# A change to a kernel

A Trainium2 kernel in raw Bass. Each change is traced through the code before it is run; then its result is given, and at the end why.

## The inputs

From the reference program:

~~~python
kernel_name = 'mk_decoder_preln_d1_seqx_r8_259a26'
~~~

The reference program's inputs, by name, type and shape:

~~~text
x: float32 [32, 64, 256]
ctx_2048: float32 [32, 64, 256]
L0_attn_Wq: float32 [256, 256]
L0_attn_Wk: float32 [256, 256]
L0_attn_Wv: float32 [256, 256]
L0_attn_Wo: float32 [256, 256]
L0_xattn_Wq: float32 [256, 256]
L0_xattn_bq: float32 [256]
L0_xattn_Wkv: float32 [256, 512]
L0_xattn_bkv: float32 [512]
L0_xattn_Wp: float32 [256, 256]
L0_xattn_bp: float32 [256]
L0_ffn_gate: float32 [8, 256]
L0_ffn_expert_bias: float32 [8]
L0_ffn_w1: float32 [8, 128, 256]
L0_ffn_w2: float32 [8, 256, 128]
L0_ffn_w3: float32 [8, 128, 256]
L0_ffn_shared_w1: float32 [128, 256]
L0_ffn_shared_w2: float32 [256, 128]
L0_ffn_shared_w3: float32 [128, 256]
~~~

## The kernel

This version passes the check below. Parts that the changes do not touch are left out, as marked.

~~~python
from contextlib import ExitStack
import numpy as np
import concourse.bass as bass
from concourse import mybir
F32 = mybir.dt.float32
BF16 = mybir.dt.bfloat16
F16 = mybir.dt.float16
U16 = mybir.dt.uint16
I32 = mybir.dt.int32
ALU = mybir.AluOpType
ACT = mybir.ActivationFunctionType
AX = mybir.AxisListType
P = 128
D = 256
C = D // P
# ... lines 16 to 18 left out
E = 8
EG = 4
# ... lines 21 to 26 left out
RING = 4
# ... lines 28 to 43 left out
    def exists(self):
        return 0 <= self.idx < T
    def count(self, n, extra=0):
        return self.idx * n + extra
    def due(self, n, extra=0):
        return self.idx * n + extra if self.idx * n + extra > 0 else None
# ... lines 50 to 54 left out
def layer_kernel(nc, a):
    with ExitStack() as ctx:
        def sb(name, shape, dt=F32):
            return ctx.enter_context(nc.sbuf_tensor(name, shape, dt))
        def sem(name):
            return ctx.enter_context(nc.semaphore(name))
        ident = sb("ident", [P, P])
        ident_bf = sb("ident_bf", [P, P], BF16)
# ... lines 63 to 68 left out
        earlier = sb("earlier", [P, E, E])
# ... lines 70 to 79 left out
        w_gate = sb("w_gate", [P, C, E])
        b_expert = sb("b_expert", [P, E])
# ... lines 82 to 84 left out
        w_1 = sb("w_1", [P, E, C, F], BF16)
        w_3 = sb("w_3", [P, E, C, F], BF16)
        w_2 = sb("w_2", [F, E, D], BF16)
# ... lines 88 to 107 left out
        w_stage = prob_t[:, 2:4].rearrange("p r a b -> p (r a b)").bitcast(F32).rearrange("p (e n) -> p e n", e=E)
# ... lines 109 to 123 left out
        normed = sb("normed", [P, 3, D])
        normed_t = sb("normed_t", [P, 3, C, P])
# ... lines 126 to 133 left out
        hs_exp = sb("hs_exp", [P, H, H])
        hs_sum = sb("hs_sum", [P, H])
        hs_inv = sb("hs_inv", [P, H])
        ho = sb("ho", [P, H, HD])
        ho_n = sb("ho_n", [P, H, HD])
        ho_t = sb("ho_t", [P, C, P])
        q_inv = sb("q_inv", [P, H])
        q_parts = sb("q_parts", [P, H, 4, HD], BF16)
        sum_inv = sb("sum_inv", [P, H])
        sum_wide = sb("sum_wide", [P, D])
        xo_raw = sb("xo_raw", [P, C, P])
        xo_t = sb("xo_t", [P, C, P])
        gate_exp = sb("gate_exp", [P, E])
        gate = sb("gate", [P, 3, E])
        ahead = sb("ahead", [P, E, E])
        beats = sb("beats", [P, E, E])
# ... lines 150 to 156 stand in the diff
        shared_h = sb("shared_h", [F, P])
        tanh = early[:, 0:2 * D].rearrange("p (e q) -> p e q", e=EG)
        expert_h = early[:, 2 * D:4 * D].bitcast(BF16).rearrange("p (e q) -> p e q", e=E)
        def heads(ap):
            return ap.rearrange("p (h d) -> p h d", h=H)
        def slot(h, i):
            return (h + i) % 2
        ps_score = ctx.enter_context(nc.psum_tensor("ps_score", [P, 2, 2, KEYS], F32))
        ps_pv = ctx.enter_context(nc.psum_tensor("ps_pv", [P, 512], F32))
        bank = {n: ctx.enter_context(nc.psum_tensor(f"ps_{n}", [P, 512], F32)) for n in (5, 6, 7)}
        q_max = bank[5][:, 0:H]
        q_float = heads(bank[6][:, D:2 * D])
        bank_bf = {n: bank[n][:, :].bitcast(BF16) for n in bank}
        qkv_loaded = sem("qkv_loaded")
        kv_loaded = sem("kv_loaded")
        cond_loaded = [sem(f"cond_loaded{i}") for i in range(T // 4)]
# ... lines 173 to 202 left out
        ln_done = [sem(f"ln_done{i}") for i in range(3)]
        ln_turned = [sem(f"ln_turned{i}") for i in range(3)]
        ln_kept = [sem(f"ln_kept{i}") for i in range(3)]
# ... lines 206 to 216 left out
        ho_kept = sem("ho_kept")
        ho_projected = sem("ho_projected")
        one_done = sem("one_done")
        xq_made = sem("xq_made")
        q_chain = sem("q_chain")
        q_turned = sem("q_turned")
        q_kept = sem("q_kept")
        rows_cleared = sem("rows_cleared")
        sum_inverted = sem("sum_inverted")
        sum_spread = sem("sum_spread")
        sum_turned = sem("sum_turned")
        xo_kept = sem("xo_kept")
        xo_done = sem("xo_done")
        xo_projected = sem("xo_projected")
        two_done = sem("two_done")
        gate_made = sem("gate_made")
# ... lines 233 to 240 stand in the diff
        hidden_made = sem("hidden_made")
        hidden_tanhed = sem("hidden_tanhed")
        hidden_chain = sem("hidden_chain")
        moe_made = sem("moe_made")
        out_done = sem("out_done")
        stored = sem("stored")
        settled = sem("settled")
        def over(ap, n):
            return ap.unsqueeze(2).to_broadcast([P, ap.shape[1], n])
        block = ctx.enter_context(nc.Block())
        @block.sync
        def _(sp):
            def load_x(t):
                if (due := (t + -1).due(1)) is not None:
                    sp.wait_ge(one_done, due)
                    sp.sem_inc(settled, 1)
# ... lines 257 to 259 left out
            for buf, name in ((ident, "ident"), (w_qkv, "w_qkv"), (rope_cos, "rope_cos"), (rope_sin, "rope_sin")):
# ... lines 261 to 275 left out
            def store(t):
                sp.wait_ge(out_done, t.count(1, 1))
                sp.sem_inc(settled, 1)
# ... lines 279 to 290 left out
        def _(pool):
# ... lines 292 to 296 left out
            def ln_scale(kind, t):
                pool.wait_ge(ln_stat[kind], t.count(2, 2))
                pool.sem_inc(settled, 1)
                if (due := t.due(1)) is not None:
                    pool.wait_ge(ln_done[kind], due)
                    pool.sem_inc(settled, 1)
                pool.tensor_scalar(var_eps[:, kind:kind + 1], mean_var[:, kind, 1:2], EPS, None, ALU.add
                    ).then_inc(ln_scaled[kind], 1)
                pool.wait_ge(ln_scaled[kind], t.count(3, 1))
                pool.sem_inc(settled, 1)
                pool.tensor_tensor(rstd[:, kind:kind + 1], var_eps[:, kind:kind + 1], minus_half[:],
                                   ALU.pow).then_inc(ln_scaled[kind], 1)
                pool.wait_ge(ln_scaled[kind], t.count(3, 2))
                pool.sem_inc(settled, 1)
                pool.tensor_scalar(shift[:, kind:kind + 1], mean_var[:, kind, 0:1],
                                   rstd[:, kind:kind + 1], -1.0, ALU.mult, ALU.mult
                    ).then_inc(ln_scaled[kind], 1)
            def shift_scores(t):
                pool.wait_ge(hs_shift, t.count(2, 1))
                pool.sem_inc(settled, 1)
                pool.tensor_tensor(hs[:], hs[:], over(hs_max[:], H), ALU.subtract).then_inc(hs_shift, 1)
            def norm_ho(t):
                pool.wait_ge(reduced, t.count(4, 4))
                pool.sem_inc(settled, 1)
                pool.wait_ge(hs_summed, t.count(2, 2))
                pool.sem_inc(settled, 1)
                if (due := t.due(1)) is not None:
                    pool.wait_ge(ho_turned, due)
                    pool.sem_inc(settled, 1)
                pool.tensor_tensor(ho_n[:], ho[:], over(hs_inv[:], HD), ALU.mult).then_inc(ho_done, 1)
            def spread_sums(t):
                pool.wait_ge(sum_inverted, t.count(1, 1))
                pool.sem_inc(settled, 1)
                if (due := t.due(1)) is not None:
                    pool.wait_ge(sum_turned, due)
                    pool.sem_inc(settled, 1)
                for c in range(C):
                    of = sum_inv[:, 2 * G * c:2 * G * c + 2 * G].rearrange("p (j g) -> p g j", j=2)
                    pool.tensor_copy(sum_wide[:, P * c:P * c + P].rearrange("p (g j d) -> p g j d", g=G, j=2),
                                     of.unsqueeze(3).to_broadcast([P, G, 2, HD])).then_inc(sum_spread, 1)
# ... lines 337 to 346 stand in the diff
                pool.tensor_scalar(gate_exp[:], gate_exp[:], 1.0, None, ALU.add).then_inc(gate_chain, 1)
                pool.wait_ge(gate_chain, t.count(13, 1))
                pool.sem_inc(settled, 1)
                pool.tensor_tensor(sig, gate_exp[:], minus_one[:].to_broadcast([P, E]), ALU.pow).then_inc(gate_chain, 1)
                pool.wait_ge(gate_chain, t.count(13, 2))
                pool.sem_inc(settled, 1)
                pool.tensor_tensor(biased, sig, b_expert[:], ALU.add).then_inc(gate_chain, 1)
                pool.wait_ge(gate_chain, t.count(13, 3))
                pool.sem_inc(settled, 1)
                pool.tensor_tensor(ahead[:], others, mine, ALU.subtract).then_inc(gate_chain, 1)
                pool.wait_ge(gate_chain, t.count(13, 4))
                pool.sem_inc(settled, 1)
                pool.tensor_scalar(ties[:], ahead[:], 0.0, None, ALU.is_equal).then_inc(gate_chain, 1)
                pool.tensor_scalar(beats[:], ahead[:], 0.0, None, ALU.is_gt).then_inc(gate_chain, 1)
                pool.wait_ge(gate_chain, t.count(13, 6))
                pool.sem_inc(settled, 1)
                pool.tensor_tensor(ties[:], ties[:], earlier[:], ALU.mult).then_inc(gate_chain, 1)
                pool.wait_ge(gate_chain, t.count(13, 7))
                pool.sem_inc(settled, 1)
                pool.tensor_tensor(beats[:], beats[:], ties[:], ALU.add).then_inc(gate_chain, 1)
                pool.wait_ge(gate_chain, t.count(13, 8))
                pool.sem_inc(settled, 1)
                pool.tensor_tensor(ties[:, :, 0:4], beats[:, :, 0:4], beats[:, :, 4:8], ALU.add
                    ).then_inc(gate_chain, 1)
                pool.wait_ge(gate_chain, t.count(13, 9))
                pool.sem_inc(settled, 1)
                pool.tensor_tensor(ties[:, :, 4:6], ties[:, :, 0:2], ties[:, :, 2:4], ALU.add
                    ).then_inc(gate_chain, 1)
                pool.wait_ge(gate_chain, t.count(13, 10))
                pool.sem_inc(settled, 1)
                pool.tensor_tensor(rank, ties[:, :, 4], ties[:, :, 5], ALU.add).then_inc(gate_chain, 1)
                pool.wait_ge(gate_chain, t.count(13, 11))
                pool.sem_inc(settled, 1)
                pool.tensor_scalar(rank, rank, 2.0, None, ALU.is_lt).then_inc(gate_chain, 1)
# ... lines 381 to 386 stand in the diff
                if (due := t.due(8)) is not None:
                    pool.wait_ge(multiplied, due)
                    pool.sem_inc(settled, 1)
                sw, out = qk[:].rearrange("p h (i j) -> p h i j", j=2), qk_sin[:].rearrange("p h (i j) -> p h i j", j=2)
                sn = rope_sin[:].rearrange("p (i j) -> p i j", j=2).unsqueeze(1).to_broadcast([P, 2 * H, HD // 2, 2])
                for j in range(2):
                    pool.tensor_tensor(out[:, :, :, j], sw[:, :, :, 1 - j], sn[:, :, :, j], ALU.mult
                        ).then_inc(rope_done, 1)
                pool.tensor_tensor(qk_rot[:], qk[:], rope_cos[:].unsqueeze(1).to_broadcast([P, 2 * H, HD]),
                                   ALU.mult).then_inc(rope_done, 1)
                pool.wait_ge(rope_done, t.count(4, 3))
                pool.sem_inc(settled, 1)
                pool.tensor_tensor(qk_rot[:], qk_rot[:], qk_sin[:], ALU.add).then_inc(rope_done, 1)
            def multiply(i, t, a_, b_):
                if (due := t.due(16, FOLDED[i - 2] - (16 if i < 2 else 0))) is not None:
                    pool.wait_ge(fold_done, due)
                    pool.sem_inc(settled, 1)
                pool.tensor_tensor(product[:, i % 2], a_, b_, ALU.mult).then_inc(multiplied, 1)
            def fold(i, t):
                r = i % 2
                pool.wait_ge(multiplied, t.count(8, i + 1))
                pool.sem_inc(settled, 1)
                if (due := t.due(4, i // 2)) is not None:
                    pool.wait_ge(reduced, due)
                    pool.sem_inc(settled, 1)
                pool.tensor_tensor(folded[:, r], product[:, r, :, :, 0:HD // 2], product[:, r, :, :, HD // 2:HD],
                                   ALU.add).then_inc(fold_done, 1)
            def fold_more(i, t):
                r = i % 2
                pool.wait_ge(fold_done, t.count(16, FOLDED[i]))
                pool.sem_inc(settled, 1)
                pool.tensor_tensor(folded[:, r, :, :, 0:HD // 4], folded[:, r, :, :, 0:HD // 4],
                                   folded[:, r, :, :, HD // 4:HD // 2], ALU.add).then_inc(fold_done, 1)
            def score_products(j, t):
                if j == 0:
                    pool.wait_ge(rope_done, t.count(4, 4))
                    pool.sem_inc(settled, 1)
                q = qk_rot[:, 0:H, :].rearrange("p (g j) d -> p g j d", g=G)[:, :, j, :]
                k = qk_rot[:, H:2 * H, :]
                multiply(j, t, q.unsqueeze(2).to_broadcast([P, G, H, HD]),
                         k.unsqueeze(1).to_broadcast([P, G, H, HD]))
            def value_products(j, t):
                if j == 0:
                    pool.wait_ge(hs_exped, t.count(1, 1))
                    pool.sem_inc(settled, 1)
                    pool.wait_ge(qkv_kept, t.count(2, 2))
                    pool.sem_inc(settled, 1)
                pr = hs_exp[:, G * j:G * j + G, :]
                multiply(G + j, t, pr.unsqueeze(2).to_broadcast([P, G, HD, H]),
                         v_tok[:].unsqueeze(1).to_broadcast([P, G, HD, H]))
            def body(t):
# ... lines 438 to 457 left out
                if m.exists():
                    ln_scale(2, m)
                if a.exists():
                    fold(0, a)
                    fold(1, a)
                    fold_more(0, a)
                if n.exists():
                    ln_scale(1, n)
                if a.exists():
                    fold_more(1, a)
                    score_products(2, a)
                    score_products(3, a)
                if m.exists():
                    choose(m)
                if a.exists():
                    fold(2, a)
# ... lines 474 to 479 stand in the diff
                    value_products(1, a)
                    fold(G, a)
                    fold(G + 1, a)
                    fold_more(G, a)
                    fold_more(G + 1, a)
            def all_scores(t):
                for j in range(0, G, 2):
                    score_products(j, t)
                    score_products(j + 1, t)
                    for i in (j, j + 1):
                        fold(i, t)
                    for i in (j, j + 1):
                        fold_more(i, t)
            first, second = Tile(0), Tile(1)
            ln_scale(0, first)
            pool.wait_ge(qkv_loaded, 16 * 4)
# ... lines 496 to 527 left out
        def _(act):
            act.wait_ge(qkv_loaded, 16 * 4)
            act.copy(ident_bf[:], ident[:]).then_inc(ident_cast, 1)
            act.copy(ident_f16[:], ident[:]).then_inc(ident_cast, 1)
            def keep_keys(t):
                act.wait_ge(k_turned, t + 1)
                act.copy(keys[:, :, P * t:P * t + P], ps_pv[:, :].bitcast(BF16).rearrange("p (a q) -> p a q", a=H // 2)
                         ).then_inc(keys_ready, 1)
            def high_part_of_keys(u):
# ... lines 537 to 542 left out
                act.copy(k_parts[:, r, :, :, 0, :].rearrange("p a h d -> p (a h) d"), k_deq[:, r]
                         ).then_inc(k_high, 1)
            def middle_part_of_keys(u):
                r = u % 2
                act.wait_ge(k_rested, u + 1)
                act.copy(k_parts[:, r, :, :, 1, :].rearrange("p a h d -> p (a h) d"), k_rest[:, r]
# ... lines 549 to 563 left out
                if 1 <= u <= T // 2:
                    middle_part_of_keys(u - 1)
            def keep_values(w):
                act.wait_ge(v_turned, w + 1)
                act.copy(values[:, 4 * w:4 * w + 4, :, 0::2, :].rearrange("p a g j d -> p (a g) j d"),
                         ps_score[:, w // 2, w % 2, :].bitcast(F16).rearrange("p (g j d) -> p g j d", j=2, d=HD)
                         ).then_inc(values_ready, 1)
            def ln_apply(kind, x, t):
                act.wait_ge(ln_scaled[kind], t.count(3, 3))
                if kind > 0:
                    act.wait_ge((one_done, two_done)[kind - 1], t.count(1, 1))
                if (due := t.due(1)) is not None:
                    act.wait_ge(ln_turned[kind], due)
                act.activation(normed[:, kind, :], x, ACT.Identity, bias=shift[:, kind:kind + 1],
                               scale=rstd[:, kind:kind + 1]).then_inc(ln_done[kind], 1)
            def ln_keep(kind, t):
# ... lines 580 to 585 stand in the diff
                if i == 0:
                    if (due := t.due(4)) is not None:
                        act.wait_ge(rope_done, due)
                    act.copy(qk[:].rearrange("p h d -> p (h d)"), bank[6][:, :]).then_inc(qkv_kept, 1)
                else:
                    if (due := t.due(8)) is not None:
                        act.wait_ge(multiplied, due)
                    act.copy(v_tok[:].rearrange("p d h -> p h d"), heads(bank[7][:, 0:D])).then_inc(qkv_kept, 1)
            def head_exp(t):
                act.wait_ge(hs_shift, t.count(2, 2))
                if (due := t.due(2)) is not None:
                    act.wait_ge(hs_summed, due)
                if (due := t.due(8)) is not None:
                    act.wait_ge(multiplied, due)
                act.activation(hs_exp[:], hs[:], ACT.Exp, scale=HD ** -0.5).then_inc(hs_exped, 1)
            def keep_ho(t):
# ... lines 602 to 604 left out
                act.copy(ho_t[:].rearrange("p c q -> p (c q)"), bank[5][:, 0:D]).then_inc(ho_kept, 1)
            def keep_queries(t):
# ... lines 607 to 611 left out
                for j in range(2):
                    rows = slice(P // 2 * j, P // 2 * j + P // 2)
                    act.copy(queries[rows, t.par, :, j, :], bank_bf[5][rows, :].rearrange("p (a q) -> p a q", q=P)
                             ).then_inc(q_kept, 1)
            def exp_head(h, t):
# ... lines 617 to 625 left out
                act.activation(prob[:, s, :].bitcast(U16), score[:, s, :], ACT.Exp,
                               bias=exp_bias[:, s:s + 1], scale=-1.0,
                               accum_out=prob_sum[:, t.par, h:h + 1]).then_inc(prob_ready, 1)
            def keep_turned(h, t):
# ... lines 630 to 636 left out
                act.copy(prob_t[:, h % RING].rearrange("p k q -> p (k q)").bitcast(I32),
                         ps_score[:, slot(h + TURN, 2)].rearrange("p b k -> p (b k)").bitcast(I32)
                         ).then_inc(turn_kept, 1)
            def keep_xo(t):
# ... lines 641 to 643 left out
                act.copy(xo_raw[:].rearrange("p c q -> p (c q)"), ps_pv[:, 0:D]).then_inc(xo_kept, 1)
            def keep_one(t):
                act.wait_ge(ln_stat[1], t.count(2, 1))
                if (due := (t + -1).due(1)) is not None:
                    act.wait_ge(xo_projected, due)
                act.copy(x_one[:, t.par, :], bank[7][:, 0:D]).then_inc(one_done, 1)
            def keep_two(t):
                act.wait_ge(ln_stat[2], t.count(2, 1))
                if (due := t.due(1)) is not None:
                    act.wait_ge(out_done, due)
                act.copy(x_two[:], bank[6][:, 0:D]).then_inc(two_done, 1)
            def gate_exponentials(t):
                act.wait_ge(gate_made, t.count(1, 1))
                if (due := t.due(13, -11)) is not None:
                    act.wait_ge(gate_chain, due)
                act.activation(gate_exp[:], bank[5][:, 0:E], ACT.Exp, scale=-1.0).then_inc(gate_exped, 1)
            def shared_tanhs(t):
                act.wait_ge(shared_made, t.count(1, 1))
# ... lines 662 to 681 stand in the diff
                    act.wait_ge(hidden_chain, due)
                act.activation(tanh[:].rearrange("p e q -> p (e q)"), bank[(5, 7)[i]][:, :], ACT.Tanh, scale=0.5
                               ).then_inc(hidden_tanhed, 1)
            def body(t):
                a, n, m, o = t + 2, t + 1, t + -1, t + -2
                late = 2 if t.starts() else 0
                behind = late // 2
                for h in range(H):
                    if o.exists() and h == 1:
                        hidden_tanh(1, o)
                    if m.exists() and h == 15:
                        hidden_tanh(0, m)
                    if t.starts() and h == 2:
                        head_exp(n)
                    if a.exists():
                        if h == 1 + behind:
# ... lines 698 to 707 left out
                        keep_two(m)
                    if n.exists() and h == 7 + late:
                        keep_ho(n)
                    if n.exists() and h == 8 + late:
                        keep_one(n)
                    if m.exists():
                        if h == 8:
                            ln_apply(2, x_two[:], m)
                        if h == 9:
                            ln_keep(2, m)
                        if h == 10:
                            gate_exponentials(m)
                    if n.exists():
                        if h == 10 + late:
                            ln_apply(1, x_one[:, n.par, :], n)
                        if h == 11 + late:
# ... lines 724 to 739 stand in the diff
                        keep_turned(H + h - TURN, m)
                    if t.exists():
                        exp_head(h, t)
            first, second = Tile(0), Tile(1)
            ln_apply(0, x_in[:, 0, :], first)
            ln_keep(0, first)
            keep_qkv(0, first)
            keep_qkv(1, first)
            act.wait_ge(kv_loaded, 16 * 3)
            for u in range(T // 2 + 2):
                if u == 4:
                    head_exp(first)
                if u == 7:
                    ln_apply(0, x_in[:, 1, :], second)
                if u == 8:
                    ln_keep(0, second)
# ... lines 756 to 770 left out
        def _(dve):
            def quantise_keys(u):
# ... lines 773 to 779 left out
                dve.tensor_scalar(k_scale[:], k_max[:], 1.0 / 127.0, FLOOR, ALU.mult, ALU.max
# ... lines 781 to 784 left out
                dve.tensor_tensor(k_int[:], kp, over(k_inv[:], HD), ALU.mult).then_inc(k_chain, 1)
# ... lines 786 to 791 left out
                dve.tensor_tensor(k_deq[:, r], k_int[:], over(k_scale[:], HD), ALU.mult
# ... lines 793 to 819 left out
            def scale_values():
                dve.wait_ge(w_loaded, 16 * 11)
                dve.wait_ge(v_chain, 2)
                dve.tensor_scalar(v_scale[:], v_max[:], 1.0 / 127.0, FLOOR, ALU.mult, ALU.max).then_inc(v_chain, 1)
# ... lines 824 to 826 left out
                for c in range(C):
                    dve.tensor_scalar(v_t[:, c, :], v_t[:, c, :], v_inv[:, c:c + 1], MAGIC, ALU.mult, ALU.add
                                      ).then_inc(v_chain, 1)
            def round_values():
# ... lines 831 to 833 left out
                for c in range(C):
                    dve.tensor_scalar(w_p[:, c, :], w_p[:, c, :], v_scale[:, c:c + 1], 1.0 / UNIT, ALU.mult, ALU.mult
# ... lines 836 to 841 left out
            def ln_gather(kind, x, t):
                if (due := t.due(3)) is not None:
                    dve.wait_ge(ln_scaled[kind], due)
                dve.bn_stats(stats[:, kind, :], x).then_inc(ln_stat[kind], 1)
            def ln_combine(kind, t):
                dve.wait_ge(ln_stat[kind], t.count(2, 1))
                dve.sem_inc(settled, 1)
                dve.bn_aggr(mean_var[:, kind, :], stats[:, kind, :]).then_inc(ln_stat[kind], 1)
# ... lines 850 to 874 left out
            def largest_query(t):
                dve.wait_ge(xq_made, t.count(1, 1))
                dve.tensor_reduce(q_max, heads(bank[6][:, 0:D]), AX.X, ALU.max, apply_absolute_value=True
                                  ).then_inc(q_chain, 1)
            def quantise_queries(t):
# ... lines 880 to 882 left out
                dve.tensor_scalar(q_neg[:, t.par, :], q_max, -HD ** -0.5 / 127.0, -FLOOR, ALU.mult, ALU.min
# ... lines 884 to 887 left out
                dve.scalar_tensor_tensor(out=q_float, in0=heads(bank[6][:, 0:D]), scalar=-HD ** -0.5,
                                         in1=over(q_inv[:], HD), op0=ALU.mult, op1=ALU.mult).then_inc(q_chain, 1)
# ... lines 890 to 892 left out
                dve.tensor_scalar(q_parts[:, :, 0:3, :], q_float.unsqueeze(2).to_broadcast([P, H, 3, HD]),
                                  MAGIC, MAGIC, ALU.add, ALU.subtract).then_inc(q_chain, 1)
            def keep_scores(h, t):
                s = h % RING
                for i in range(2):
# ... lines 898 to 906 left out
                    dve.tensor_scalar(score[:, s, HALF * i:HALF * i + HALF], ps_score[:, slot(h, i)].rearrange("p b k -> p (b k)"),
                                      q_neg[:, t.par, h:h + 1], None, ALU.mult, ALU.min,
# ... lines 909 to 916 left out
            def keep_turned(h, t):
                dve.wait_ge(turn_made, t.count(H, h + 1))
                if (due := t.due(H, h - RING + 1)) is not None:
                    dve.wait_ge(pv_done, due)
                dve.tensor_copy(prob_t[:, h % RING].rearrange("p k q -> p (k q)").bitcast(I32),
                                ps_score[:, slot(h + TURN, 2)].rearrange("p b k -> p (b k)").bitcast(I32)
                                ).then_inc(turn_kept, 1)
            def cross_sum(t):
                dve.wait_ge(prob_ready, t.count(H, H))
                if (due := t.due(2)) is not None:
                    dve.wait_ge(sum_spread, due)
                dve.reciprocal(sum_inv[:], prob_sum[:, t.par, :]).then_inc(sum_inverted, 1)
            def cross_norm(t):
                dve.wait_ge(sum_turned, t.count(1, 1))
                dve.wait_ge(xo_kept, t.count(1, 1))
                if (due := t.due(1)) is not None:
# ... lines 933 to 946 stand in the diff
                dve.wait_ge(chain, t.count(n, at + 1))
                dve.scalar_tensor_tensor(out=out, in0=th, scalar=0.5, in1=second, op0=ALU.mult, op1=ALU.mult
                                         ).then_inc(chain, 1)
            def shared_hidden(t):
                dve.wait_ge(shared_tanhed, t.count(1, 1))
                if (due := t.due(1)) is not None:
                    dve.wait_ge(moe_made, due)
                silu_mul(t, shared_chain, 2, 0, shared_h[:], shared_tanh[:], bank[7][:, 0:P],
                         bank[7][:, P:2 * P])
            def expert_hidden(i, t):
                dve.wait_ge(hidden_tanhed, t.count(2, i + 1))
                dve.wait_ge(hidden_made, t.count(4, 2 * i + 2))
                if (due := t.due(1)) is not None:
                    dve.wait_ge(moe_made, due)
                if (due := t.due(4, 2 * i)) is not None:
                    dve.wait_ge(hidden_chain, due)
                flat = lambda b: b.rearrange("p e q -> p (e q)")
                silu_mul(t, hidden_chain, 4, 2 * i, flat(expert_h[:, EG * i:EG * i + EG]), flat(tanh[:]),
                         bank[(5, 7)[i]][:, :], bank[(6, 5)[i]][:, :])
            def add_out(t):
# ... lines 967 to 969 left out
                dve.tensor_tensor(x_out[:], x_two[:], bank[6][:, 0:D], ALU.add).then_inc(out_done, 1)
            def loaded(t):
                dve.wait_ge(x_loaded[t.par], t.pairs(16, 16))
            def body(t):
                a, n, m, o = t + 2, t + 1, t + -1, t + -2
                late = 2 if t.starts() else 0
                for h in range(H):
# ... lines 977 to 1016 left out
                        if h == 2:
                            add_out(o)
                    if m.exists():
                        if h == 5:
                            cross_norm(m)
                        if h == 6:
                            dve.wait_ge(xo_projected, m.count(1, 1))
                            ln_gather(2, bank[6][:, 0:D], m)
                            ln_combine(2, m)
                    if n.exists() and not t.starts():
                        if h == 0:
                            invert_sums(n)
                    if n.exists() and h == 8 + late:
                        dve.wait_ge(ho_projected, n.count(1, 1))
                        ln_gather(1, bank[7][:, 0:D], n)
                    if n.exists() and h == 8 + late:
                        ln_combine(1, n)
# ... lines 1034 to 1041 stand in the diff
                    if a.exists():
                        if h == 14:
                            largest_score(a)
            first, second = Tile(0), Tile(1)
            loaded(first)
            ln_gather(0, x_in[:, 0, :], first)
            ln_combine(0, first)
            dve.memset(routed_both[:].bitcast(F32), 0.0).then_inc(rows_set, 1)
            dve.memset(q_parts[:], 0.0).then_inc(rows_set, 1)
            dve.wait_ge(rows_set, 2)
            for u in range(T // 2 + 2):
                keys_step(u)
                if u == 2:
                    reduce_scores(0, first)
                if u == 3:
                    reduce_scores(1, first)
                    largest_score(first)
# ... lines 1059 to 1074 left out
            ln_gather(1, bank[7][:, 0:D], first)
# ... lines 1076 to 1083 left out
        def _(pe):
            def product_chunks(out, lhs, rhs, start=True, stop=True):
                for c in range(C):
                    mm = pe.matmul(out, lhs[c], rhs[c], start=start and c == 0, stop=stop and c == C - 1)
                return mm
            def turn_two(out, src):
                for c in range(C):
                    mm = pe.transpose(out[:, P * c:P * c + P], src[:, P * c:P * c + P], ident[:])
                return mm
            pe.wait_ge(qkv_loaded, 16 * 4)
            def key_product(u):
                if 6 * (u - 1) - 2 > 0:
                    pe.wait_ge(k_chain, 6 * (u - 1) - 2)
                for i in range(2):
# ... lines 1098 to 1101 left out
                    mm = pe.matmul(o, ones_row[:], b_k[:], start=False, stop=True)
                mm.then_inc(k_product, 1)
# ... lines 1104 to 1110 left out
            def turn_keys(t):
# ... lines 1112 to 1115 left out
                for j in range(H // 2):
                    mm = pe.transpose(ps_pv[:, :].bitcast(BF16)[:, P * j:P * j + P],
                                      k_parts[:, t // 2 % 2, t % 2, 2 * j:2 * j + 2].rearrange("p h a d -> p (h a d)"),
                                      ident_bf[:])
                mm.then_inc(k_turned, 1)
# ... lines 1121 to 1129 left out
            def turn_values(w):
# ... lines 1131 to 1134 left out
                for i in range(4):
                    for c in range(C):
                        t = 4 * w + i
                        mm = pe.transpose(out[:, D * i + P * c:D * i + P * c + P], v_tq[:, c, P * t:P * t + P],
                                          ident_f16[:])
                mm.then_inc(v_turned, 1)
            def ln_turn(kind, t):
                pe.wait_ge(ln_done[kind], t.count(1, 1))
                if kind == 1:
                    if (due := (t + -1).due(1)) is not None:
                        pe.wait_ge(gate_exped, due)
                turn_two(bank[5], normed[:, kind, :]).then_inc(ln_turned[kind], 1)
            def queries_or_keys(i, t):
# ... lines 1148 to 1151 left out
                pe.wait_ge(ln_kept[0], t.count(1, 1))
                mm = product_chunks(bank[6][:, D * i:D * i + D], [normed_t[:, 0, c, :] for c in range(C)],
                                    [w_qkv[:, c, D * i:D * i + D] for c in range(C)])
                if i == 1:
                    mm.then_inc(qkv_made, 1)
            def own_values(c, t):
                mm = pe.matmul(bank[7][:, 0:D], normed_t[:, 0, c, :], w_qkv[:, c, 2 * D:3 * D], start=c == 0,
                               stop=c == C - 1)
                if c == C - 1:
                    mm.then_inc(qkv_made, 1)
            def ho_turn(t):
                pe.wait_ge(ho_done, t.count(1, 1))
                turn_two(bank[5], ho_n[:].rearrange("p h d -> p (h d)")).then_inc(ho_turned, 1)
            def ho_project(t):
# ... lines 1166 to 1169 left out
                product_chunks(bank[7][:, 0:D], [ho_t[:, c, :] for c in range(C)], [w_o[:, c, :] for c in range(C)],
                               stop=False)
                pe.matmul(bank[7][:, 0:D], ident[:], x_in[:, t.par, :], start=False, stop=True).then_inc(ho_projected, 1)
            def xq(t):
                pe.wait_ge(ln_kept[1], t.count(1, 1))
                if (due := (t + -1).due(1)) is not None:
                    pe.wait_ge(two_done, due)
                product_chunks(bank[6][:, 0:D], [normed_t[:, 1, c, :] for c in range(C)],
                               [w_xq[:, c, :] for c in range(C)], stop=False)
                pe.matmul(bank[6][:, 0:D], ones_row[:], b_xq[:], start=False, stop=True).then_inc(xq_made, 1)
            def q_turn(t):
                pe.wait_ge(q_chain, t.count(5, 5))
                for j in range(H // 2):
                    mm = pe.transpose(bank_bf[5][:, P * j:P * j + P],
                                      q_parts[:, 2 * j:2 * j + 2].rearrange("p h a d -> p (h a d)"), ident_bf[:])
                mm.then_inc(q_turned, 1)
            def scores(h, i, t):
# ... lines 1187 to 1192 left out
                for b in range(2):
                    k0 = HALF * i + KEYS * b
                    mm = pe.matmul(ps_score[:, slot(h, i), b, :], queries[:, t.par, h // 2, h % 2, :],
                                   keys[:, h // 2, k0:k0 + KEYS], start=True, stop=True)
                mm.then_inc(score_made, 1)
            def turn(h, t):
# ... lines 1199 to 1203 left out
                for i in range(T):
                    mm = pe.transpose(out[:, P * i:P * i + P], prob[:, h % RING, P * i:P * i + P], ident_f16[:])
                mm.then_inc(turn_made, 1)
            def times_values(h, t):
# ... lines 1208 to 1214 left out
                for i in range(T):
                    for j in range(2):
                        mm = pe.matmul(out[j], beside_zeros(values, i, h + j), prob_t[:, (h + j) % RING, i, :],
                                       start=(i == 0 and first), stop=(i == T - 1 and last))
                        if i == T - 1:
                            mm.then_inc(pv_done, 1)
            def sum_turn(t):
                pe.wait_ge(sum_spread, t.count(2, 2))
                for c in range(C):
                    mm = pe.transpose(bank[5][:, P * c:P * c + P], sum_wide[:, P * c:P * c + P], ident[:])
                mm.then_inc(sum_turned, 1)
            def xo_project(t):
                pe.wait_ge(xo_done, t.count(1, 1))
                if (t + 3).exists():
                    pe.wait_ge(qkv_kept, (t + 3).count(2, 1))
                if (due := t.due(1)) is not None:
                    pe.wait_ge(out_done, due)
                pe.wait_ge(one_done, t.count(1, 1))
                out = bank[6][:, 0:D]
                product_chunks(out, [xo_t[:, c, :] for c in range(C)], [w_p[:, c, :] for c in range(C)], stop=False)
                pe.matmul(out, ident[:], x_one[:, t.par, :], start=False, stop=False)
                pe.matmul(out, ones_row[:], b_p[:], start=False, stop=True).then_inc(xo_projected, 1)
            def gate_and_shared(i, t):
                xt = [normed_t[:, 2, c, :] for c in range(C)]
                if i == 0:
                    pe.wait_ge(ln_kept[2], t.count(1, 1))
                    product_chunks(bank[5][:, 0:E], xt, [w_gate[:, c, :] for c in range(C)]).then_inc(gate_made, 1)
                    if (t + 2).exists():
                        pe.wait_ge(one_done, (t + 2).count(1, 1))
# ... lines 1244 to 1261 stand in the diff
                if i == 0 and j == 0:
                    if t.starts():
                        pe.wait_ge(stage_cast, 3)
                    if (t + 2).exists():
                        pe.wait_ge(q_kept, (t + 2).count(2, 2))
                if i == 1 and j == 1:
                    pe.wait_ge(hidden_chain, t.count(4, 2))
                w = (w_1, w_3)[j]
                for e in range(EG):
                    mm = product_chunks(bank[b][:, P * e:P * e + P], [w[:, EG * i + e, c, :] for c in range(C)],
                                        [routed_t[:, EG * i + e, c, :] for c in range(C)])
                mm.then_inc(hidden_made, 1)
            def experts_out(t):
                pe.wait_ge(hidden_chain, t.count(4, 4))
                out = bank[6][:, 0:D]
                pe.matmul(out, shared_h[:], w_s2[:], start=True, stop=False)
                for e in range(E):
                    mm = pe.matmul(out, expert_h[:, e, :], w_2[:, e, :], start=False, stop=(e == E - 1))
                mm.then_inc(moe_made, 1)
            def body(t):
# ... lines 1282 to 1284 left out
                for h in range(H):
# ... lines 1286 to 1319 left out
                    if n.exists():
                        if h == 7 + late:
                            ho_turn(n)
                        if h == 8 + late:
                            ho_project(n)
                    if m.exists():
                        if h == 9:
                            ln_turn(2, m)
                        if h in (10, 11):
                            gate_and_shared(h - 10, m)
                    if n.exists():
                        if h == 11 + late:
                            ln_turn(1, n)
                        if h == 12 + late:
                            xq(n)
                        if h == 13 + late:
# ... lines 1336 to 1342 stand in the diff
                        turn(h - TURN, t)
                    if h < TURN and m.exists():
                        turn(H + h - TURN, m)
            first, second = Tile(0), Tile(1)
            ln_turn(0, first)
            queries_or_keys(0, first)
            queries_or_keys(1, first)
            own_values(0, first)
            own_values(1, first)
            pe.wait_ge(kv_loaded, 16 * 3)
            pe.wait_ge(const_made, 3)
            pe.wait_ge(ident_cast, 2)
            for u in range(T // 2 + 2):
                if u < T // 4:
                    pe.wait_ge(cond_loaded[u], 16)
                keys_and_values(u)
# ... lines 1359 to 1375 left out
def kernel(x, ctx_2048, L0_attn_Wq, L0_attn_Wk, L0_attn_Wv, L0_attn_Wo, L0_xattn_Wq, L0_xattn_bq,
# ... lines 1377 to 1382 left out
    def experts_in(w):
        return np.asarray(w).reshape(E, F, C, P).transpose(3, 0, 2, 1).reshape(P, E, C * F)
# ... lines 1385 to 1392 left out
    arrays = {
# ... lines 1394 to 1405 left out
        "b_expert": np.broadcast_to(np.asarray(L0_ffn_expert_bias).reshape(1, E), (P, E)),
# ... lines 1407 to 1414 left out
        "ident": np.eye(P, dtype=np.float32),
        "earlier": np.broadcast_to(np.tril(np.ones((E, E), np.float32), -1), (P, E, E)),
# ... lines 1417 to 1419 left out
    aps = {n: nc.dram_tensor(f"in_{n}", v.shape, F32, kind="ExternalInput").ap() for n, v in arrays.items()}
    aps["out"] = nc.dram_tensor("out_0", (T, P, D), F32, kind="ExternalOutput").ap()
# ... lines 1422 to 1424 left out
~~~

## The check

Each version is built for the chip and then run in the instruction-level simulator with its race detector on. The run must end, and the outputs must be finite and agree with the reference within bounds. A version can fail by a data race, a semaphore race, a deadlock, NaN or inf, wrong values, a read of memory that it has not written, or a refusal by the build. The simulator fills memory that was never written with NaN and refuses most reads of bytes that still belong to an earlier tile. The race detector takes semaphore waits and drains, with what follows from them, as order. Queue order serves between TensorE's matmuls and transposes, except in the row-tile case below; on another engine it does not order a compute instruction's write after an earlier compute instruction's read, whatever the distance. It also counts as data races, when nothing orders them, two engines on one PSUM bank and 32-partition quadrant, reads included; two matmuls from different row tiles of one tiling mode into one bank and quadrant; and two Pool instructions in which different Q7 cores both read or both write the same 16 partitions, the cores being counted from each operand's start partition. A wait on an engine's compute instruction covers its earlier compute instructions. Most reads of SBUF or PSUM bytes last written under another tensor's name are refused, padding included.

## Change 1, to the kernel above

~~~diff
--- before.py
+++ after.py
@@ -150,7 +150,7 @@
         ties = sb("ties", [P, E, E])
         routed_gate = sb("routed_gate", [P, E])
         routed_both = sb("routed_both", [P, 2, E * D], BF16)
-        routed = routed_both[:, 0, :].rearrange("p (e d) -> p e d", e=E)
+        gate_wide = routed_both[:, 0, :].bitcast(F32).rearrange("p (e q) -> p e q", e=E)
         routed_t = routed_both[:, 1, :].rearrange("p (e c q) -> p e c q", e=E, c=C)
         k_parts = routed_both[:].rearrange("p r (a h b d) -> p r a h b d", a=2, h=H, b=4)
         shared_tanh = sb("shared_tanh", [F, P])
@@ -233,8 +233,8 @@
         shared_made = sem("shared_made")
         gate_exped = sem("gate_exped")
         gate_chain = sem("gate_chain")
-        routed_done = [sem(f"routed_done{i}") for i in range(2)]
-        routed_turned = sem("routed_turned")
+        gate_spread = sem("gate_spread")
+        gate_kept = sem("gate_kept")
         routed_kept = sem("routed_kept")
         shared_tanhed = sem("shared_tanhed")
         shared_chain = sem("shared_chain")
@@ -337,10 +337,9 @@
             def choose(t):
                 pool.wait_ge(gate_exped, t.count(1, 1))
                 pool.sem_inc(settled, 1)
-                for i in range(2):
-                    if (due := t.due(EG)) is not None:
-                        pool.wait_ge(routed_done[i], due)
-                        pool.sem_inc(settled, 1)
+                if (due := t.due(2)) is not None:
+                    pool.wait_ge(gate_spread, due)
+                    pool.sem_inc(settled, 1)
                 sig, biased, rank = gate[:, 0, :], gate[:, 1, :], gate[:, 2, :]
                 mine = biased.unsqueeze(2).to_broadcast([P, E, E])
                 others = biased.unsqueeze(1).to_broadcast([P, E, E])
@@ -381,6 +380,18 @@
                 pool.wait_ge(gate_chain, t.count(13, 12))
                 pool.sem_inc(settled, 1)
                 pool.tensor_tensor(routed_gate[:], rank, sig, ALU.mult).then_inc(gate_chain, 1)
+            def route(i, t):
+                pool.wait_ge(gate_kept, t.count(2, i + 1))
+                pool.sem_inc(settled, 1)
+                pool.wait_ge(ln_kept[2], t.count(1, 1))
+                pool.sem_inc(settled, 1)
+                if (due := t.due(4)) is not None:
+                    pool.wait_ge(hidden_made, due)
+                    pool.sem_inc(settled, 1)
+                pool.tensor_tensor(routed_t[:, EG * i:EG * i + EG],
+                                   normed_t[:, 2].unsqueeze(1).to_broadcast([P, EG, C, P]),
+                                   gate_wide[:, EG * i:EG * i + EG, :].unsqueeze(2).to_broadcast([P, EG, C, P]),
+                                   ALU.mult).then_inc(routed_kept, 1)
             def rope(t):
                 pool.wait_ge(qkv_kept, t.count(2, 1))
                 pool.sem_inc(settled, 1)
@@ -474,6 +485,9 @@
                     fold(3, a)
                     fold_more(2, a)
                     fold_more(3, a)
+                if m.exists():
+                    route(0, m)
+                    route(1, m)
                 if a.exists():
                     shift_scores(a)
                     value_products(0, a)
@@ -580,6 +594,9 @@
                 act.wait_ge(ln_turned[kind], t.count(1, 1))
                 if (due := t.due((2, 1, 1)[kind])) is not None:
                     act.wait_ge((qkv_made, xq_made, shared_made)[kind], due)
+                if kind == 2:
+                    if (due := t.due(2)) is not None:
+                        act.wait_ge(routed_kept, due)
                 act.copy(normed_t[:, kind].rearrange("p c q -> p (c q)"), bank[5][:, 0:D]).then_inc(ln_kept[kind], 1)
             def keep_qkv(i, t):
                 act.wait_ge(qkv_made, t.count(2, i + 1))
@@ -662,20 +679,12 @@
                 if (due := t.due(2)) is not None:
                     act.wait_ge(shared_chain, due)
                 act.activation(shared_tanh[:], bank[7][:, 0:P], ACT.Tanh, scale=0.5).then_inc(shared_tanhed, 1)
-            def route(i, t):
-                act.wait_ge(gate_chain, t.count(13, 13))
-                act.wait_ge(ln_done[2], t.count(1, 1))
+            def keep_gates(i, t):
+                act.wait_ge(gate_spread, t.count(2, i + 1))
                 if (due := t.due(2)) is not None:
-                    act.wait_ge(routed_turned, due)
-                for e in range(EG * i, EG * i + EG):
-                    act.activation(routed[:, e, :], normed[:, 2, :], ACT.Copy, scale=routed_gate[:, e:e + 1]
-                                   ).then_inc(routed_done[i], 1)
-            def keep_routed(i, t):
-                act.wait_ge(routed_turned, t.count(2, i + 1))
-                if (due := t.due(4)) is not None:
-                    act.wait_ge(hidden_made, due)
-                act.copy(routed_t[:, EG * i:EG * i + EG].rearrange("p e c q -> p (e c q)"), bank_bf[6 + i]
-                         ).then_inc(routed_kept, 1)
+                    act.wait_ge(routed_kept, due)
+                act.copy(gate_wide[:, EG * i:EG * i + EG, :].rearrange("p e q -> p (e q)"), bank[6 + i][:, :]
+                         ).then_inc(gate_kept, 1)
             def hidden_tanh(i, t):
                 act.wait_ge(hidden_made, t.count(4, 2 * i + 1))
                 if (due := t.due(4, 2 * i)) is not None:
@@ -724,16 +733,12 @@
                             ln_keep(1, n)
                     if m.exists() and h == 12:
                         shared_tanhs(m)
-                    if m.exists() and h == 11:
-                        route(0, m)
-                    if m.exists() and t.exists() and h == 12:
-                        route(1, m)
                     if n.exists() and h == 13 + late:
                         keep_queries(n)
+                    if m.exists() and h in (13, 14):
+                        keep_gates(h - 13, m)
                     if a.exists() and h == 14:
                         head_exp(a)
-                    if m.exists() and h in (13, 14):
-                        keep_routed(h - 13, m)
                     if h >= TURN and t.exists() and h not in DVE_KEEPS:
                         keep_turned(h - TURN, t)
                     if h < TURN and m.exists():
@@ -933,14 +938,6 @@
                     dve.wait_ge(xo_projected, due)
                 dve.tensor_tensor(xo_t[:].rearrange("p c q -> p (c q)"), bank[5][:, 0:D],
                                   xo_raw[:].rearrange("p c q -> p (c q)"), ALU.mult).then_inc(xo_done, 1)
-            def route_last(t):
-                dve.wait_ge(gate_chain, t.count(13, 13))
-                dve.wait_ge(ln_done[2], t.count(1, 1))
-                if (due := t.due(2)) is not None:
-                    dve.wait_ge(routed_turned, due)
-                for e in range(EG, E):
-                    dve.tensor_scalar(routed[:, e, :], normed[:, 2, :], routed_gate[:, e:e + 1], None, ALU.mult
-                                      ).then_inc(routed_done[1], 1)
             def silu_mul(t, chain, n, at, out, th, first_, second):
                 dve.scalar_tensor_tensor(out=th, in0=th, scalar=1.0, in1=first_, op0=ALU.add, op1=ALU.mult
                                          ).then_inc(chain, 1)
@@ -1034,8 +1031,6 @@
                     if m.exists():
                         if h == 13:
                             shared_hidden(m)
-                            if not t.exists():
-                                route_last(m)
                     if n.exists() and h == 12 + late:
                         largest_query(n)
                         quantise_queries(n)
@@ -1244,18 +1239,15 @@
                     product_chunks(bank[7][:, 0:P], [w_s1[:, c, :] for c in range(C)], xt)
                 else:
                     product_chunks(bank[7][:, P:2 * P], [w_s3[:, c, :] for c in range(C)], xt).then_inc(shared_made, 1)
-            def routed_turn(i, t):
-                if (due := t.due(EG, EG)) is not None:
-                    pe.wait_ge(routed_done[i], due)
+            def spread_gates(i, t):
+                pe.wait_ge(gate_chain, t.count(13, 13))
                 pe.wait_ge(two_done, t.count(1, 1))
                 if i == 1:
                     pe.wait_ge(shared_chain, t.count(2, 2))
                 for e in range(EG):
-                    for c in range(C):
-                        j = C * e + c
-                        mm = pe.transpose(bank_bf[6 + i][:, P * j:P * j + P],
-                                          routed[:, EG * i + e, P * c:P * c + P], ident_bf[:])
-                mm.then_inc(routed_turned, 1)
+                    mm = pe.matmul(bank[6 + i][:, P * e:P * e + P], routed_gate[:, EG * i + e:EG * i + e + 1]
+                                   .to_broadcast([P, P]), ident[:], start=True, stop=True)
+                mm.then_inc(gate_spread, 1)
             def experts(i, j, t):
                 b = ((5, 6), (7, 5))[i][j]
                 pe.wait_ge(routed_kept, t.count(2, i + 1))
@@ -1336,7 +1328,7 @@
                             q_turn(n)
                     if m.exists():
                         if h in (13, 14):
-                            routed_turn(h - 13, m)
+                            spread_gates(h - 13, m)
                         if h == 15:
                             experts(0, 0, m)
                     if h >= TURN and t.exists():
~~~

### Trace

1. Hunks in order.
 - Views: `routed` goes. `gate_wide` is half 0 of `routed_both` seen as fp32 [P, 8, 128]. `routed_t` (half 1) and `k_parts` (both halves) stay.
 - Semaphores: `routed_done[0..1]` and `routed_turned` go; `gate_spread` and `gate_kept` come.
 - Pool `choose`: its reuse wait becomes `gate_spread` at 2t.
 - Pool `route(i, t)`: new, writes `routed_t`, increments `routed_kept`.
 - Pool body: `route(0, m)` and `route(1, m)` sit after `fold_more(3, a)` and before `shift_scores(a)`.
 - ACT `ln_keep`: kind 2 waits for `routed_kept` at 2t.
 - ACT `route` and `keep_routed` go; `keep_gates` copies bank 6+i to `gate_wide`.
 - ACT body: `keep_gates` at h = 13, 14, ahead of `head_exp(a)`.
 - DVE `route_last` and its call go.
 - PE `routed_turn` becomes `spread_gates`, four fp32 matmuls into bank 6+i, at the same h = 13, 14.

2. Shapes. `routed_both` is bf16 [P, 2, E*D]; E*D = 2048, so half 0 is 4096 bytes, or 1024 fp32 = 8 × 128. `gate_wide[:, 4i:4i+4, :]` flattens to 512 fp32, matching `bank[6 + i][:, :]`. `routed_t` is 8 × 2 × 128 = 2048 bf16, exactly half 1. The two views do not overlap.

3. Does the matmul give the wanted value? The stationary operand is `routed_gate[:, e:e+1]` broadcast to [128 tokens, 128], the moving one `ident`. As the Trainium skill's tensor engine page says, the result is `lhsT.T @ rhs`: out[m, n] = sum over k of gate[k]·ident[k, n] = gate[n] on every partition. `normed_t[p, 2, c, q]` is feature c·128+p of token q. The product is feature times that token's gate, and `experts` reads `routed_t[:, e, c, :]` with features on partitions. This is the layout the old transposes gave. The old path rounded the product to bf16 once; here it also rounds once, on the Pool output.

4. Are the operands legal? Both matmul operands are fp32 SBUF with 128 partitions; the output is 128 fp32 columns, four of them filling 512 columns of one bank. Each has `start=True`. The PSUM page says that clears bits of the whole bank and not data; no group continues, so the earlier column blocks survive. The stationary has column step 0, an ordinary access pattern with dim 0 stepping a row; nothing in the rules given forbids it. Pool's three operands are all SBUF, [P, 4, 2, 128], at most three free dims, like `multiply`'s. fp32 in and bf16 out touches no PSUM.

5. `routed_gate` reuse. Tile 0: Pool's 13th `gate_chain` increment writes it; PE waits for 13. Tile 1: `choose` waits for `gate_spread` ≥ 2, both spreads of tile 0, then writes; PE waits for 26. Tile t: 2t and 13t+13. The count is 13 per tile: ops 1 to 12, with the pair taking it from 4 to 6, and the last. Pool's own rewriting of `gate` and `ahead` after the previous reads is ordered too, since `gate_spread` follows `gate_chain` 13t.

6. `gate_wide` reuse. `keep_gates(i, t)` waits for `gate_spread` 2t+i+1 and `routed_kept` 2t. Tile 0, i=0: gate_spread 1, no reuse wait. Tile 3: 7 or 8, and routed_kept 6, meaning all Pool reads of tile 2. `route(i, t)` waits for `gate_kept` 2t+i+1. Increments come from ACT alone, Pool alone and PE alone on their respective semaphores, so each threshold has one meaning.

7. First writes over `k_parts`. ACT's `keep_keys` waits `k_turned` up to the last tile, so ACT's first `keep_gates` follows PE's last read of `k_parts`. `routed_t`, now written by Pool, is the new suspicion: does Pool know of those reads? `route` waits for `gate_kept`, whose increment lies on ACT behind those waits, so the order follows. The name stays `routed_both`, so no stale-name read arises.

8. `routed_t` reuse. Pool waits for `hidden_made` 4t, all four `experts` groups of the previous tile. PE's `experts(i, ...)` waits for `routed_kept` 2t+i+1. Two increments per tile, as before.

9. `normed_t[:, 2]` gains a Pool reader. `route` waits `ln_kept[2]` t+1. The next overwrite, `ln_keep(2, t+1)`, waits `routed_kept` 2(t+1), both routes of tile t, besides `shared_made`. `normed[:, 2]` loses its ACT and DVE readers; `ln_apply` still waits on `ln_turned`.

10. Banks 6 and 7 before the spread. The old wait on `routed_done` is gone. Bank 6: `two_done` t+1 covers `keep_two` and, through `ln_stat[2]`, DVE's gather. At the same h = 13, `q_turn(n)` precedes and waits `q_chain` 5, so DVE's query reads and writes in bank 6 are over. When n is absent only `keep_two` matters. Bank 7: `shared_chain` 2t+2 covers DVE, and `shared_tanhed` behind it covers ACT.

11. Banks after the spread. ACT reads bank 6 while PE fills bank 7, separate banks. `experts(0, 0)` waits `routed_kept` 2t+1, behind `gate_kept` 2t+1, so bank 6 is read before `experts(0, 1)` writes it. Bank 7 is written by `experts(1, 0)` after `routed_kept` 2t+2. Any order that ran through ACT's later work holds as well: the read sits no later on ACT than before.

12. Can the new Pool position close a cycle? Middle trip: Pool's `route(1, m)` needs `keep_gates(1, m)` at ACT h = 14, which needs PE's spread at 14, which needs DVE's `shared_hidden(m)` at 13, which needs ACT's tanh at 12. `head_exp(a)` needs `shift_scores(a)`, after `route` on Pool; on ACT it stands after `keep_gates(1, m)`. With the reverse order ACT and Pool would block each other; the new placement avoids that. DVE's `largest_score(a)` at 14 comes after `shared_hidden`, so value reductions, which need `head_exp(a)`, cannot lie ahead of it for tile a. PE's `experts(0, 0, m)` at 15 and ACT's `hidden_tanh(0, m)` at 15 come after both copies. Pool's `hidden_made` 4t needs only the previous tile's experts, whose second half is consumed early in this trip by `hidden_tanh(1, o)` at h = 1.

13. Last trip with m: t absent, m last, a and n absent. `choose(m)` and both routes run, and ACT's `keep_gates` is guarded by m alone; both halves get counted, and `route_last` has no remaining waiter. First trip: m absent, nothing new runs.

14. Removed waits: ACT's own wait on `gate_chain` at h = 11. `gate_exponentials` keeps its `gate_chain` 13t−11 wait, the second op of the previous tile, the last to read `gate_exp`. ACT's `hidden_made` wait moved to Pool with the write. Left-out lines between these points in the PE, ACT and DVE bodies cannot be checked.

15. Weighing: no fault emerges from the printed lines. The riskiest new access is Pool's read of `normed_t[:, 2]` against ACT's next overwrite, closed by `act.wait_ge(routed_kept, due)` in `ln_keep`; next is the Pool–ACT cycle, closed by `keep_gates` standing before `head_exp`. The version is expected to pass, with residual doubt over the step-0 stationary operand and unseen lines.

Verdict before the run: it passes the check (chance of passing: 83 in 100).

### Result

The version passed the check.

## Why change 1 passed

A near version deadlocked:

~~~text
DeadlockException: Deadlock detected!
simulate(): machine quiescent with 26 timeline(s) still parked — deadlock:
  core 0 I-11345: parked on SemWait { wait: SyncWait { sync_type: semaphore, id: 131, ant_name: Some("turn_kept"), wait_mode: sem_ge_imm, wait_value: Some(30), wait_reg: None }, receive_overhead_ns: 29 }
  core 0 I-3849: parked on SemWait { wait: SyncWait { sync_type: semaphore, id: 156, ant_name: Some("hs_shift"), wait_mode: sem_ge_imm, wait_value: Some(8), wait_reg: None }, receive_overhead_ns: 4 }
[cut]
~~~

From that version to this one:

~~~diff
--- before.py
+++ after.py
@@ -389,10 +389,8 @@
                     pool.wait_ge(hidden_made, due)
                     pool.sem_inc(settled, 1)
-                for c in range(C):
-                    rt = pool.tensor_tensor(routed_t[:, EG * i:EG * i + EG, c, :],
-                                            normed_t[:, 2, c, :].unsqueeze(1).to_broadcast([P, EG, P]),
-                                            gate_wide[:, EG * i:EG * i + EG, :], ALU.mult)
-                    if c == C - 1:
-                        rt.then_inc(routed_kept, 1)
+                pool.tensor_tensor(routed_t[:, EG * i:EG * i + EG],
+                                   normed_t[:, 2].unsqueeze(1).to_broadcast([P, EG, C, P]),
+                                   gate_wide[:, EG * i:EG * i + EG, :].unsqueeze(2).to_broadcast([P, EG, C, P]),
+                                   ALU.mult).then_inc(routed_kept, 1)
             def rope(t):
                 pool.wait_ge(qkv_kept, t.count(2, 1))
@@ -738,8 +736,8 @@
                     if n.exists() and h == 13 + late:
                         keep_queries(n)
+                    if m.exists() and h in (13, 14):
+                        keep_gates(h - 13, m)
                     if a.exists() and h == 14:
                         head_exp(a)
-                    if m.exists() and h in (13, 14):
-                        keep_gates(h - 13, m)
                     if h >= TURN and t.exists() and h not in DVE_KEEPS:
                         keep_turned(h - TURN, t)
~~~

The riskiest place is the order of two ACT calls at h = 14. Pool's body runs `route(0, m)`, `route(1, m)` and only then `shift_scores(a)`. `route(1, m)` waits for `gate_kept`, which ACT's `keep_gates(1, m)` raises. `head_exp(a)` waits with `act.wait_ge(hs_shift, t.count(2, 2))`, whose second increment comes from `shift_scores(a)`. In the passing version `keep_gates` precedes `head_exp`, so ACT supplies `gate_kept` before it waits on Pool.

The near version had `head_exp(a)` first. When t is tile 1, a is tile 3 and m is tile 0. Tile 0 has no m, so this is the first trip on which both exist. ACT waits at `head_exp(3)` for 3·2 + 2 = 8; Pool waits in `route(1, 0)` for `gate_kept` 2; the copy that would give it stands behind ACT's wait. The message shows `hs_shift` with `wait_value: Some(8)`, which fits exactly. The `turn_kept` 30 wait is likely downstream, behind ACT's stalled queue; the cut message does not print the `gate_kept` wait. The rule comes from the code: each engine meets its waits in program order, so a wait may not precede the instruction that the other engine needs first.

On a chip. No chip run of this version is shown, and a pass in the simulator leaves that open.

The trace in hindsight. The forecast was right. Step 12 decided it: it named both waits and said that "with the reverse order ACT and Pool would block each other", which fits the `hs_shift` wait that the near version's message prints.

One figure is false. Step 10 says `q_turn(n)` "waits `q_chain` 5". The code has `t.count(5, 5)`, and with m present n is at least tile 2, so the least value is 15. The ordering drawn from it stands.

The pass settles the step-0 stationary operand for the build and simulator only. Parts of the body orders in steps 12 and 14 rested on left-out lines.

To carry over. When a change puts a cross-engine handoff into two in-order streams that already hand work to each other, list both engines' waits in program order for the first trip on which both tiles exist, and check that on at least one of the two engines the supplier stands ahead of its own engine's wait.
